# A change to a kernel

A Trainium2 kernel in raw Bass. Each change is traced through the code before it is run; then its result is given, and at the end why.

## The inputs

From the reference program:

~~~python
kernel_name = 'mk_dlrm_tower_d1_rec_r8_9a555a'
~~~

The reference program's inputs, by name, type and shape:

~~~text
r_dense_x: float32 [512, 128]
ids: int32 [512, 26]
tbl_0: float32 [125000, 128]
tbl_1: float32 [1000, 128]
tbl_2: float32 [12500, 128]
tbl_3: float32 [12500, 128]
tbl_4: float32 [1250, 128]
tbl_5: float32 [1000, 128]
tbl_6: float32 [1250, 128]
tbl_7: float32 [12500, 128]
tbl_8: float32 [1000, 128]
tbl_9: float32 [1000, 128]
tbl_10: float32 [1000, 128]
tbl_11: float32 [1250, 128]
tbl_12: float32 [1000, 128]
tbl_13: float32 [1000, 128]
tbl_14: float32 [1000, 128]
tbl_15: float32 [12500, 128]
tbl_16: float32 [1000, 128]
tbl_17: float32 [12500, 128]
tbl_18: float32 [1250, 128]
tbl_19: float32 [1000, 128]
tbl_20: float32 [1250, 128]
tbl_21: float32 [12500, 128]
tbl_22: float32 [12500, 128]
tbl_23: float32 [1250, 128]
tbl_24: float32 [1250, 128]
tbl_25: float32 [1000, 128]
W_top1: float32 [479, 512]
b_top1: float32 [512]
W_top2: float32 [512, 256]
b_top2: float32 [256]
W_top3: float32 [256, 1]
~~~

## The kernel

This version passes the check below.

~~~python
from contextlib import ExitStack
import concourse.bass as bass
from concourse import mybir
P = 128
B = 512
D = 128
NTAB = 26
F = NTAB + 1
DENSE = NTAB
PAIRS = F * (F - 1) // 2
N1, N2 = 512, 256
TILES = B // P
S = 32
SLOTS = P // S
FJ = F - 1
GW = SLOTS * FJ
GM = (SLOTS - 1) * S + FJ
QB = 4
GB = S // QB
BANK = 512
ZC = 3
ZK = PAIRS // ZC
C1, C2 = N1 // P, N2 // P
LOOKUP = [1, 5, 8, 9, 10, 12, 13, 14]
NL = len(LOOKUP)
EARLY = 3
FULL = NL - 1
LATER_T = 2
VOC = 1000
VC = 8
VK = VOC // VC
VM = VK // 16 * 16
ACHUNKS = [2] * (FULL - 1) + [3, 2]
ABEFORE = [sum(ACHUNKS[:_k]) for _k in range(NL + 1)]
VD = 3
RAW = 3
WARM = (4, 15)
ROWB = 3
GATHER = [f for f in range(NTAB) if f not in LOOKUP[:FULL]]
NGA = len(GATHER)
GROUPS = [([DENSE] + GATHER)[_n:min(_n + 4, NGA)] for _n in range(0, NGA, 4)]
GROUPS += [GATHER[-1:]]
NG = len(GROUPS)
def group_of(t, g):
    return [f for f in GROUPS[g] if t < LATER_T or f not in LOOKUP]
def first_tile(k):
    return 0 if k < FULL else LATER_T
AFTER_TABLE = [[] if _k == 0 else [_k - 1] for _k in range(FULL)] + [[]]
BEFORE = sum(AFTER_TABLE, [])[-1] + 1
LATER = list(range(BEFORE, 2 * NG))
LATER_BANKS = [GB * (_k + 1) // (len(LATER) + 1) for _k in range(len(LATER))]
assert NG <= BEFORE
AHEAD = 2
def features_up_to(c):
    return next(n for n in range(F) if n * (2 * F - n - 1) // 2 >= (c + 1) * ZK)
APACK = features_up_to(0)
APACK_MORE = 4
PPACK = 6
DPACK = F - 1 - APACK - APACK_MORE - PPACK
def runs(group):
    out = []
    for k, f in enumerate(group):
        if out and out[-1][1] + out[-1][2] == f:
            out[-1][2] += 1
        else:
            out.append([k, f, 1])
    return out
def build(nc, dense, ids, tables, W1, b1, W2, b2, W3, y):
    fp32 = mybir.dt.float32
    fp32r = mybir.dt.float32r
    u32 = mybir.dt.uint32
    i32 = mybir.dt.int32
    ALU = mybir.AluOpType
    ACT = mybir.ActivationFunctionType
    with ExitStack() as ctx:
        def sb(name, shape, dt=fp32):
            return ctx.enter_context(nc.sbuf_tensor(name, shape, dt))
        def ps(name, shape):
            return ctx.enter_context(nc.psum_tensor(name, shape, fp32))
        def sem(name):
            return ctx.enter_context(nc.semaphore(name))
        ids_sb = sb("ids_sb", [P, TILES, NTAB], i32)
        ids_r = sb("ids_r", [P, TILES, NTAB], fp32r)
        idsT = sb("idsT", [NTAB, B], fp32r)
        rows = sb("rows", [P, ROWB, NGA, D])
        dense_sb = sb("dense_sb", [P, TILES, D])
        ident = sb("ident", [P, P])
        ident_r = sb("ident_r", [P, P], fp32r)
        vnr_i = sb("vnr_i", [P, VC], i32)
        vnr = sb("vnr", [P, VC])
        table_raw = sb("table_raw", [VK, RAW, VC, D])
        table_hi = sb("table_hi", [VK, 2, VC, D], fp32r)
        table_lo = sb("table_lo", [VK, 2, VC, D], fp32r)
        onehot = sb("onehot", [VK, 2, VC, B], fp32r)
        featT = sb("featT", [P, TILES, S, SLOTS, S])
        denseT = sb("denseT", [P, TILES, P])
        gram = sb("gram", [P, 2, FJ, S])
        gramT = sb("gramT", [P, FJ, S])
        away = sb("away", [VK, ACHUNKS[FULL - 1] + ACHUNKS[NL - 1], B])
        z = sb("z", [P, 2, PAIRS])
        zT = sb("zT", [ZK, ZC, 2, P])
        w1z = sb("w1z", [ZK, ZC, N1])
        w1d = sb("w1d", [D, N1])
        w2 = sb("w2", [P, C1, N2])
        w3 = sb("w3", [P, C2])
        b1c = sb("b1c", [P, C1])
        b2c = sb("b2c", [P, C2])
        h1T = sb("h1T", [P, 2, C1, P])
        h2T = sb("h2T", [P, 2, C2, P])
        y_row = sb("y_row", [1, P, TILES])
        ps_tp = [ps(f"ps_tp{i}", [P, 4, P]) for i in range(2)]
        ps_gram = [ps(f"ps_gram{i}", [P, BANK]) for i in range(2)]
        ps_z = ps("ps_z", [P, BANK // P, P])
        ps_h1 = [ps(f"ps_h1{i}", [P, TILES, P]) for i in range(2)]
        last_z = [ps_tp[0][0:ZK, 0, :], ps_z[0:ZK, 1, :], ps_gram[0][0:ZK, 0:P]]
        ps_h2 = [ps("ps_h2", [P, BANK // P, P])] * (TILES - 1) + [ps_tp[1]]
        table_bank = [ps_gram[k % 2] for k in range(FULL)] + [ps_h2[0][:, :, :].rearrange("d t p -> d (t p)")]
        ids_in = sem("ids_in")
        dense_in = sem("dense_in")
        w1_in = sem("w1_in")
        w2_in = sem("w2_in")
        small_in = sem("small_in")
        raw_in = [sem(f"raw_in_{i}") for i in range(RAW)]
        ident_zero = sem("ident_zero")
        ident_ready = sem("ident_ready")
        vnr_ready = sem("vnr_ready")
        rows_in = [[sem(f"rows_in_{t}_{g}") for g in range(NG)] for t in range(TILES)]
        pad_ready = sem("pad_ready")
        rim_ready = sem("rim_ready")
        consts_ready = sem("consts_ready")
        hi_done = sem("hi_done")
        lo_done = sem("lo_done")
        ids_bc = sem("ids_bc")
        idsT_done = sem("idsT_done")
        idsT_ready = sem("idsT_ready")
        onehot_dve = sem("onehot_dve")
        away_done = sem("away_done")
        warm_done = sem("warm_done")
        onehot_act = sem("onehot_act")
        table_done = sem("table_done")
        table_used = sem("table_used")
        group_done = sem("group_done")
        group_used = sem("group_used")
        gram_done = sem("gram_done")
        gram_act = sem("gram_act")
        gram_dve = sem("gram_dve")
        gramT_done = sem("gramT_done")
        z_done = sem("z_done")
        z_pool = sem("z_pool")
        z_act = sem("z_act")
        ztp_done = sem("ztp_done")
        zT_done = sem("zT_done")
        ztp_last = sem("ztp_last")
        zT_first = sem("zT_first")
        h1_done = sem("h1_done")
        h1_relu = sem("h1_relu")
        h2_done = sem("h2_done")
        h2_relu = sem("h2_relu")
        y_done = sem("y_done")
        y_copied = sem("y_copied")
        y_out = sem("y_out")
        block = ctx.enter_context(nc.Block())
        @block.sync
        def _(sp):
            def load_table(k):
                src = tables[LOOKUP[k]].rearrange("(k c) d -> k c d", c=VC)
                if k >= RAW:
                    sp.wait_ge(hi_done, k - RAW + 1)
                    sp.wait_ge(lo_done, k - RAW + 1)
                sp.dma_start(table_raw[0:VM, k % RAW], src[0:VM]).then_inc(raw_in[k % RAW], 16)
                sp.dma_start(table_raw[VM:VK, k % RAW], src[VM:VK]).then_inc(raw_in[k % RAW], 16)
            sp.dma_start(ids_sb[:, :, :], ids.rearrange("(p t) f -> p t f", t=TILES)).then_inc(ids_in, 16)
            for k in range(RAW):
                load_table(k)
            sp.dma_start(dense_sb[:, :, :], dense.rearrange("(p t) d -> p t d", t=TILES)).then_inc(dense_in, 16)
            for k in range(RAW, NL):
                load_table(k)
            sp.dma_start(w1z[:, :, :], W1[0:PAIRS, :].rearrange("(c k) n -> k c n", c=ZC)).then_inc(w1_in, 16)
            sp.dma_start(w1d[:, :], W1[PAIRS:PAIRS + D, :]).then_inc(w1_in, 16)
            sp.dma_start(w2[:, :, :], W2.rearrange("(c p) n -> p c n", p=P)).then_inc(w2_in, 16)
            with nc.allow_non_contiguous_dma(reason="three short vectors laid along the partitions"):
                sp.dma_start(b1c[:, :], b1.rearrange("(c p) -> p c", p=P)).then_inc(small_in, 16)
                sp.dma_start(b2c[:, :], b2.rearrange("(c p) -> p c", p=P)).then_inc(small_in, 16)
                sp.dma_start(w3[:, :], W3.rearrange("(c p) o -> p (c o)", p=P)).then_inc(small_in, 16)
            sp.wait_ge(y_copied, TILES)
            sp.dma_start(y.rearrange("(a b) o -> a (b o)", a=1), y_row[:, :, :].rearrange("a p t -> a (p t)")
                         ).then_inc(y_out, 16)
            sp.wait_ge(y_out, 16)
        @block.gpsimd
        def _(pool):
            nc.gpsimd.memset(ident[:, :], 0.0).then_inc(ident_zero, 1)
            nc.gpsimd.iota(vnr_i[:, :], pattern=[[1, VC]], base=0, channel_multiplier=VC).then_inc(vnr_ready, 1)
            pool.wait_ge(ident_zero, 1)
            nc.gpsimd.affine_select(out=ident[:, :], in_=ident[:, :], compare_op=ALU.not_equal, fill=1.0,
                                    base=0, pattern=[[-1, P]], channel_multiplier=1).then_inc(ident_ready, 1)
            pool.wait_ge(ident_ready, 1)
            nc.gpsimd.memset(gram[P - S:P, :, :, :], 0.0).then_inc(rim_ready, 1)
            pool.wait_ge(ids_in, 16)
            group_nr = {f: g for g, group in enumerate(GROUPS) for f in group}
            for t in range(TILES):
                if t >= ROWB:
                    pool.wait_ge(group_done, NG * (t - ROWB + 1))
                for n, f in enumerate(GATHER):
                    if f not in group_of(t, group_nr[f]):
                        continue
                    pool.indirect_dma_start(
                        out=rows[:, t % ROWB, n, :], out_offset=None, in_=tables[f],
                        in_offset=bass.IndirectOffsetOnAxis(ap=ids_sb[:, t, f:f + 1].bitcast(u32), axis=0),
                    ).then_inc(rows_in[t][group_nr[f]], 16)
            t = TILES - 1
            pool.wait_ge(gramT_done, 2 * (t + 1))
            pool.wait_ge(ztp_done, t - 1)
            for j in range(F - 1 - PPACK, F - 1):
                at = j * (2 * F - j - 1) // 2
                nc.gpsimd.tensor_copy(z[:, t % 2, at:at + F - 1 - j], gramT[:, j, j:FJ]).then_inc(z_pool, 1)
        @block.tensor
        def _(pe):
            def keep_busy(count):
                for _ in range(count):
                    nc.tensor.matmul(ps_z[:, :, :], ident_r[:, :],
                                     ident_r[:, :].rearrange("k (o p) -> k o p", o=1).broadcast_to([P, BANK // P, P]),
                                     start=True, stop=True)
            def broadcast_ids(k):
                f = LOOKUP[k]
                t = first_tile(k)
                if k < EARLY:
                    for t in range(TILES):
                        last = nc.tensor.matmul(ps_h1[k % 2][:, t, :], ids_r[:, t, f:f + 1].broadcast_to([P, P]),
                                                ident_r[:, :], start=True, stop=True)
                else:
                    pe.wait_ge(idsT_ready, 1)
                    last = nc.tensor.matmul(ps_h1[k % 2][0:VK, t:TILES, :].rearrange("k t p -> k (t p)"),
                                            ident_r[0:NTAB, f:f + 1].broadcast_to([NTAB, VK]), idsT[:, t * P:B],
                                            start=True, stop=True)
                last.then_inc(ids_bc, 1)
            def lookup(k):
                if 2 <= k < FULL:
                    pe.wait_ge(table_used, k - 1)
                at = first_tile(k) * P
                pe.wait_ge(hi_done, k + 1)
                pe.wait_ge(lo_done, k + 1)
                for c in range(VC):
                    if c in (0, VD):
                        pe.wait_ge(onehot_dve, 2 * k + c // VD + 1)
                    if c == VD and k + 2 < NL:
                        pe.wait_ge(away_done, ABEFORE[max(k, 1) + 1])
                        broadcast_ids(k + 2)
                    if c >= VC - ACHUNKS[k]:
                        pe.wait_ge(onehot_act, ABEFORE[k + 1] - VC + c + 1)
                    for part in (table_hi, table_lo):
                        last = nc.tensor.matmul(table_bank[k][:, at:B], part[:, k % 2, c, :], onehot[:, k % 2, c, at:B],
                                                start=c == 0 and part is table_hi,
                                                stop=c == VC - 1 and part is table_lo)
                last.then_inc(table_done, 1)
            def transpose_group(n):
                t, g = n // NG, n % NG
                if n >= 2:
                    pe.wait_ge(group_used, n - 1)
                pe.wait_ge(rows_in[t][g], 16 * len([f for f in group_of(t, g) if f != DENSE]))
                for k, f in enumerate(group_of(t, g)):
                    if f == DENSE and t == 0:
                        pe.wait_ge(dense_in, 16)
                    src = dense_sb[:, t, :] if f == DENSE else rows[:, t % ROWB, GATHER.index(f), :]
                    last = nc.tensor.transpose(ps_tp[n % 2][:, k, :], src, ident[:, :])
                last.then_inc(group_done, 1)
            def gram_banks(t, banks):
                if banks[0] == 0:
                    pe.wait_ge(group_used, NG * (t + 1))
                    pe.wait_ge(table_used, FULL if t < LATER_T else NL)
                    if t == 0:
                        pe.wait_ge(pad_ready, 2)
                for g in banks:
                    n = t * GB + g
                    if n >= 2:
                        pe.wait_ge(gram_act, n - 1)
                        pe.wait_ge(gram_dve, n - 1)
                    for k in range(QB):
                        q = g * QB + k
                        last = nc.tensor.matmul(ps_gram[n % 2][0:GM, k * GW:(k + 1) * GW],
                                                featT[:, t, q, :, :].rearrange("d s f -> d (s f)")[:, 1:1 + GM],
                                                featT[:, t, q, :, 0:FJ], start=True, stop=True)
                    last.then_inc(gram_done, 1)
            def transpose_z(t):
                pe.wait_ge(z_done, (F - 1) * (t + 1))
                if t >= 1:
                    pe.wait_ge(zT_done, t)
                for c in range(ZC):
                    last = nc.tensor.transpose(ps_z[0:ZK, c, :], z[:, t % 2, c * ZK:(c + 1) * ZK], ident[:, :])
                last.then_inc(ztp_done, 1)
            def transpose_last_z(c):
                t = TILES - 1
                pe.wait_ge(z_act, APACK if c == 0 else APACK + APACK_MORE)
                if c >= 1:
                    packed = features_up_to(c) - APACK - APACK_MORE
                    pe.wait_ge(z_done, (F - 1) * t + min(packed, DPACK))
                    pe.wait_ge(zT_done, t)
                if c == ZC - 1:
                    pe.wait_ge(z_pool, PPACK)
                nc.tensor.transpose(last_z[c], z[:, t % 2, c * ZK:(c + 1) * ZK], ident[:, :]).then_inc(ztp_last, 1)
            def layer1_last_pairs(c):
                t = TILES - 1
                if c == 0:
                    pe.wait_ge(zT_first, 1)
                else:
                    pe.wait_ge(zT_done, t + c)
                for half in range(2):
                    for n in range(C1 // 2):
                        m = slice((half * C1 // 2 + n) * P, (half * C1 // 2 + n + 1) * P)
                        last = nc.tensor.matmul(ps_h1[half][:, n, :], w1z[:, c, m], zT[:, c, t % 2, :],
                                                start=False, stop=n == C1 // 2 - 1 and c == ZC - 1)
                    if c == ZC - 1:
                        last.then_inc(h1_done, 1)
            def layer1_dense(t, half):
                if t == 0:
                    pe.wait_ge(w1_in, 32)
                else:
                    pe.wait_ge(h1_relu, C1 * (t - 1) + C1 // 2 * (half + 1))
                for n in range(C1 // 2):
                    m = slice((half * C1 // 2 + n) * P, (half * C1 // 2 + n + 1) * P)
                    nc.tensor.matmul(ps_h1[half][:, n, :], w1d[:, m], denseT[:, t, :], start=n == 0, stop=False)
            def layer1(t, half):
                layer1_dense(t, half)
                pe.wait_ge(zT_done, t + 1)
                for n in range(C1 // 2):
                    m = slice((half * C1 // 2 + n) * P, (half * C1 // 2 + n + 1) * P)
                    for c in range(ZC):
                        last = nc.tensor.matmul(ps_h1[half][:, n, :], w1z[:, c, m], zT[:, c, t % 2, :],
                                                start=False, stop=n == C1 // 2 - 1 and c == ZC - 1)
                last.then_inc(h1_done, 1)
            def layer2(t, chunks=range(C1)):
                if t == 0:
                    pe.wait_ge(w2_in, 16)
                elif t < TILES - 1 and chunks[0] == 0:
                    pe.wait_ge(y_copied, t)
                for c in chunks:
                    pe.wait_ge(h1_relu, C1 * t + c + 1)
                    for n in range(C2):
                        last = nc.tensor.matmul(ps_h2[t][:, n, :], w2[:, c, n * P:(n + 1) * P], h1T[:, t % 2, c, :],
                                                start=c == 0 and n == 0, stop=c == C1 - 1 and n == C2 - 1)
                if chunks[-1] == C1 - 1:
                    last.then_inc(h2_done, 1)
            def layer3(t):
                pe.wait_ge(h2_relu, C2 * (t + 1))
                if t == 0:
                    pe.wait_ge(small_in, 48)
                for c in range(C2):
                    last = nc.tensor.matmul(ps_h2[t][0:1, C2, :], w3[:, c:c + 1], h2T[:, t % 2, c, :],
                                            start=c == 0, stop=c == C2 - 1)
                last.then_inc(y_done, 1)
            pe.wait_ge(consts_ready, 2)
            keep_busy(WARM[0])
            pe.wait_ge(consts_ready, 3)
            broadcast_ids(0)
            broadcast_ids(1)
            for t in range(TILES):
                last = nc.tensor.matmul(ps_h2[0][0:NTAB, t, :], ids_r[:, t, :], ident_r[:, :], start=True, stop=True)
            last.then_inc(idsT_done, 1)
            keep_busy(WARM[1])
            pe.wait_ge(ident_ready, 1)
            for k in range(NL):
                lookup(k)
                for n in AFTER_TABLE[k]:
                    transpose_group(n)
            at = 0
            for bank, n in zip(LATER_BANKS, LATER):
                gram_banks(0, range(at, bank))
                transpose_group(n)
                at = bank
            gram_banks(0, range(at, GB))
            gram_banks(1, range(0, 4))
            transpose_group(2 * NG)
            gram_banks(1, range(4, GB))
            transpose_z(0)
            transpose_group(2 * NG + 1)
            for t in range(2, TILES):
                for half in range(2):
                    layer1(t - 2, half)
                transpose_group(NG * t + AHEAD)
                transpose_z(t - 1)
                if t < TILES - 1:
                    transpose_group(NG * t + AHEAD + 1)
                    transpose_group(NG * t + AHEAD + 2)
                    layer2(t - 2, range(0, 2))
                    transpose_group(NG * t + NG - 1)
                    layer2(t - 2, range(2, C1))
                else:
                    layer2(t - 2)
                    layer1(t - 1, 0)
                    transpose_group(NG * t + AHEAD + 1)
                    layer3(t - 2)
                    layer1(t - 1, 1)
                    transpose_group(NG * t + AHEAD + 2)
                    transpose_group(NG * t + NG - 1)
                    layer2(t - 1, range(0, 2))
                gram_banks(t, range(0, 4))
                if t < TILES - 1:
                    layer3(t - 2)
                    transpose_group(NG * (t + 1))
                gram_banks(t, range(4, GB))
                if t < TILES - 1:
                    transpose_group(NG * (t + 1) + 1)
            t = TILES - 1
            for half in range(2):
                layer1_dense(t, half)
            layer2(t - 1, range(2, C1))
            transpose_last_z(0)
            transpose_last_z(1)
            layer1_last_pairs(0)
            transpose_last_z(2)
            layer1_last_pairs(1)
            layer1_last_pairs(2)
            layer2(t)
            layer3(t - 1)
            layer3(t)
        @block.scalar
        def _(act):
            def split_hi(k):
                act.wait_ge(raw_in[k % RAW], 32 * (k // RAW + 1))
                if k >= 2:
                    act.wait_ge(table_done, k - 1)
                nc.scalar.copy(table_hi[:, k % 2], table_raw[:, k % RAW]).then_inc(hi_done, 1)
            def away_at(k):
                return 0 if k % 2 == (FULL - 1) % 2 else ACHUNKS[FULL - 1]
            def write_away(k):
                act.wait_ge(ids_bc, k + 1)
                if k == 0:
                    act.wait_ge(onehot_dve, 2)
                if k >= 2:
                    act.wait_ge(onehot_act, ABEFORE[k - 1])
                t = first_tile(k)
                for a in range(ACHUNKS[k]):
                    c = VC - ACHUNKS[k] + a
                    nc.scalar.activation(away[:, away_at(k) + a, t * P:B],
                                         ps_h1[k % 2][0:VK, t:TILES, :].rearrange("k t p -> k (t p)"),
                                         ACT.Abs, scale=-1.0, bias=vnr[0:VK, c:c + 1]
                                         ).then_inc(away_done, 1)
            def write_onehot(k):
                if k >= 2:
                    act.wait_ge(table_done, k - 1)
                for a in range(ACHUNKS[k]):
                    act.wait_ge(away_done, ABEFORE[2] if k == 0 else ABEFORE[k] + a + 1)
                    at = first_tile(k) * P
                    nc.scalar.activation(onehot[:, k % 2, VC - ACHUNKS[k] + a, at:B], away[:, away_at(k) + a, at:B], ACT.Relu,
                                         scale=-1.0, bias=1.0).then_inc(onehot_act, 1)
            def copy_table(k):
                f = LOOKUP[k]
                act.wait_ge(table_done, k + 1)
                t = first_tile(k)
                nc.scalar.copy(featT[:, t:TILES, :, :, f].rearrange("d t q s -> d t s q"),
                               table_bank[k][:, t * P:B].rearrange("d (t s q) -> d t s q", s=SLOTS, q=S)
                               ).then_inc(table_used, 1)
            def copy_group(n):
                t, g = n // NG, n % NG
                act.wait_ge(group_done, n + 1)
                if DENSE in GROUPS[g]:
                    nc.scalar.copy(denseT[:, t, :], ps_tp[n % 2][:, GROUPS[g].index(DENSE), :])
                for k, f, m in runs(group_of(t, g)):
                    last = nc.scalar.copy(featT[:, t, :, :, f:f + m].rearrange("d q s f -> d f s q"),
                                          ps_tp[n % 2][:, k:k + m, :].rearrange("d f (s q) -> d f s q", q=S))
                last.then_inc(group_used, 1)
            def copy_gram(t, banks):
                if t >= 2:
                    act.wait_ge(gramT_done, 2 * (t - 1))
                for g in banks:
                    n = t * GB + g
                    act.wait_ge(gram_done, n + 1)
                    for s in (0, 1):
                        src = ps_gram[n % 2][s * S:(s + 1) * S, 0:QB * GW].rearrange(
                            "i (q s j) -> i s j q", q=QB, s=SLOTS)[:, s]
                        last = nc.scalar.copy(gram[s * S:(s + 1) * S, t % 2, :, g * QB:(g + 1) * QB], src)
                    last.then_inc(gram_act, 1)
            def pack_pairs(t, features):
                act.wait_ge(gramT_done, 2 * t + (1 if features[0] == 0 else 2))
                act.wait_ge(ztp_done, t - 1)
                for j in features:
                    at = j * (2 * F - j - 1) // 2
                    nc.scalar.copy(z[:, t % 2, at:at + F - 1 - j], gramT[:, j, j:FJ]).then_inc(z_act, 1)
            def relu1(t, half):
                if t == 0:
                    act.wait_ge(small_in, 48)
                act.wait_ge(h1_done, 2 * t + half + 1)
                for n in range(half * C1 // 2, (half + 1) * C1 // 2):
                    nc.scalar.activation(h1T[:, t % 2, n, :], ps_h1[n // 2][:, n % 2, :], ACT.Relu,
                                         bias=b1c[:, n:n + 1]).then_inc(h1_relu, 1)
            def relu2(t):
                act.wait_ge(h2_done, t + 1)
                for n in range(C2):
                    nc.scalar.activation(h2T[:, t % 2, n, :], ps_h2[t][:, n, :], ACT.Relu,
                                         bias=b2c[:, n:n + 1]).then_inc(h2_relu, 1)
            act.wait_ge(consts_ready, 1)
            nc.scalar.activation(away[:, 0, 0:VC], vnr[0:VK, :], ACT.Abs).then_inc(warm_done, 1)
            act.wait_ge(warm_done, 1)
            act.wait_ge(pad_ready, 1)
            nc.scalar.copy(featT[:, TILES // 2:TILES, :, 0:SLOTS - 1, F:S],
                           featT[:, 0:TILES // 2, :, 0:SLOTS - 1, F:S]).then_inc(pad_ready, 1)
            act.wait_ge(consts_ready, 3)
            split_hi(0)
            write_away(1)
            split_hi(1)
            write_away(0)
            write_onehot(0)
            for k in range(1, NL):
                write_onehot(k)
                if k == 1:
                    act.wait_ge(idsT_done, 1)
                    nc.scalar.copy(idsT[:, :], ps_h2[0][0:NTAB, :, :].rearrange("f t p -> f (t p)")
                                   ).then_inc(idsT_ready, 1)
                if k + 1 < NL:
                    write_away(k + 1)
                    split_hi(k + 1)
                copy_table(k - 1)
                for n in AFTER_TABLE[k - 1]:
                    copy_group(n)
            copy_table(NL - 1)
            for n in AFTER_TABLE[NL - 1]:
                copy_group(n)
            at = 0
            for bank, n in zip(LATER_BANKS, LATER):
                copy_gram(0, range(at, bank))
                copy_group(n)
                at = bank
            copy_gram(0, range(at, GB))
            copy_gram(1, range(0, 4))
            copy_group(2 * NG)
            copy_gram(1, range(4, GB))
            copy_group(2 * NG + 1)
            for t in range(2, TILES):
                for half in range(2):
                    relu1(t - 2, half)
                copy_group(NG * t + AHEAD)
                if t == TILES - 1:
                    relu2(t - 2)
                    relu1(t - 1, 0)
                copy_group(NG * t + AHEAD + 1)
                if t == TILES - 1:
                    relu1(t - 1, 1)
                for g in range(AHEAD + 2, NG):
                    copy_group(NG * t + g)
                if t < TILES - 1:
                    relu2(t - 2)
                copy_gram(t, range(0, 4))
                if t < TILES - 1:
                    copy_group(NG * (t + 1))
                copy_gram(t, range(4, GB))
                if t < TILES - 1:
                    copy_group(NG * (t + 1) + 1)
            t = TILES - 1
            pack_pairs(t, range(APACK))
            pack_pairs(t, range(APACK, APACK + APACK_MORE))
            act.wait_ge(ztp_last, 1)
            act.wait_ge(h1_done, 2 * (t - 1))
            nc.scalar.copy(zT[:, 0, t % 2, :], last_z[0]).then_inc(zT_first, 1)
            relu2(t - 1)
            relu1(t, 0)
            relu1(t, 1)
            relu2(t)
        @block.vector
        def _(dve):
            def split_lo(k):
                dve.wait_ge(hi_done, k + 1)
                if k >= 2:
                    dve.wait_ge(table_done, k - 1)
                nc.vector.tensor_tensor(table_lo[:, k % 2], table_raw[:, k % RAW], table_hi[:, k % 2].bitcast(fp32),
                                        ALU.subtract).then_inc(lo_done, 1)
            def write_onehot(k, starts):
                if k == 0:
                    dve.wait_ge(ids_bc, 1)
                else:
                    dve.wait_ge(away_done, ABEFORE[k + 1] if k >= 2 else ACHUNKS[1])
                if k >= 2:
                    dve.wait_ge(table_done, k - 1)
                t = first_tile(k)
                for c in starts:
                    end = VD if c == 0 else VC - ACHUNKS[k]
                    part = [VK, end - c, B - t * P]
                    nc.vector.tensor_tensor(
                        onehot[:, k % 2, c:end, t * P:B],
                        ps_h1[k % 2][0:VK, t:TILES, :].rearrange("k t (o p) -> k o (t p)", o=1).broadcast_to(part),
                        vnr[0:VK, c:end].rearrange("k (c o) -> k c o", o=1).broadcast_to(part),
                        ALU.is_equal).then_inc(onehot_dve, 1)
            def copy_gram(t, banks):
                for g in banks:
                    n = t * GB + g
                    dve.wait_ge(gram_done, n + 1)
                    if g == 0 and t >= 2:
                        dve.wait_ge(gramT_done, 2 * (t - 1))
                    if n == 0:
                        dve.wait_ge(rim_ready, 1)
                    for s in (2, 3):
                        rows_of = slice(s * S, min((s + 1) * S, GM))
                        src = ps_gram[n % 2][rows_of, 0:QB * GW].rearrange(
                            "i (q s j) -> i s j q", q=QB, s=SLOTS)[:, s]
                        last = nc.vector.tensor_copy(gram[rows_of, t % 2, :, g * QB:(g + 1) * QB], src)
                    last.then_inc(gram_dve, 1)
            def transpose_gram(t, part):
                low, high = (0, APACK) if part == 0 else (APACK, FJ)
                dve.wait_ge(gram_act, (t + 1) * GB)
                dve.wait_ge(gram_dve, (t + 1) * GB)
                if t >= 1:
                    dve.wait_ge(z_done, (F - 1) * t)
                nc.vector.transpose(gramT[:, low:high, :].rearrange("b j i -> b (j i)"),
                                    gram[:, t % 2, low:high, :].rearrange("p j q -> p (j q)")).then_inc(gramT_done, 1)
            def pack_pairs(t, features):
                dve.wait_ge(gramT_done, 2 * (t + 1))
                if t >= 2:
                    dve.wait_ge(ztp_done, t - 1)
                for j in features:
                    at = j * (2 * F - j - 1) // 2
                    nc.vector.tensor_copy(z[:, t % 2, at:at + F - 1 - j], gramT[:, j, j:FJ]).then_inc(z_done, 1)
            def copy_zT(t):
                dve.wait_ge(ztp_done, t + 1)
                if t >= 2:
                    dve.wait_ge(h1_done, 2 * (t - 1))
                nc.vector.tensor_copy(zT[:, :, t % 2, :], ps_z[0:ZK, 0:ZC, :]).then_inc(zT_done, 1)
            def copy_last_zT(c):
                t = TILES - 1
                dve.wait_ge(ztp_last, c + 1)
                dve.wait_ge(h1_done, 2 * (t - 1))
                nc.vector.tensor_copy(zT[:, c, t % 2, :], last_z[c]).then_inc(zT_done, 1)
            def copy_y(t):
                dve.wait_ge(y_done, t + 1)
                nc.vector.tensor_copy(y_row[:, :, t], ps_h2[t][0:1, C2, :]).then_inc(y_copied, 1)
            dve.wait_ge(vnr_ready, 1)
            nc.vector.tensor_copy(vnr[:, :], vnr_i[:, :]).then_inc(consts_ready, 1)
            dve.wait_ge(ident_ready, 1)
            nc.vector.tensor_copy(ident_r[:, :], ident[:, :]).then_inc(consts_ready, 1)
            nc.vector.memset(featT[:, 0:TILES // 2, :, 0:SLOTS - 1, F:S], 0.0).then_inc(pad_ready, 1)
            dve.wait_ge(ids_in, 16)
            nc.vector.tensor_copy(ids_r[:, :, :], ids_sb[:, :, :]).then_inc(consts_ready, 1)
            dve.wait_ge(consts_ready, 3)
            write_onehot(0, [0, VD])
            split_lo(0)
            for k in range(1, NL):
                write_onehot(k, [0])
                split_lo(k)
                write_onehot(k, [VD])
            copy_gram(0, range(GB))
            transpose_gram(0, 0)
            copy_gram(1, range(0, 1))
            transpose_gram(0, 1)
            copy_gram(1, range(1, 2))
            pack_pairs(0, range(0, 8))
            copy_gram(1, range(2, 3))
            pack_pairs(0, range(8, 17))
            copy_gram(1, range(3, 4))
            pack_pairs(0, range(17, F - 1))
            copy_gram(1, range(4, GB))
            copy_zT(0)
            for part in range(2):
                transpose_gram(1, part)
            pack_pairs(1, range(F - 1))
            for t in range(2, TILES):
                copy_zT(t - 1)
                if t == TILES - 1:
                    copy_y(t - 2)
                copy_gram(t, range(0, 5))
                if t < TILES - 1:
                    copy_y(t - 2)
                copy_gram(t, range(5, GB))
                for part in range(2):
                    transpose_gram(t, part)
                pack_pairs(t, range(F - 1) if t < TILES - 1 else range(APACK + APACK_MORE, F - 1 - PPACK))
            copy_last_zT(1)
            copy_last_zT(2)
            copy_y(TILES - 2)
            copy_y(TILES - 1)
_INS = ["r_dense_x", "ids"] + [f"tbl_{i}" for i in range(NTAB)] + ["W_top1", "b_top1", "W_top2", "b_top2", "W_top3"]
def kernel(**inputs):
    import numpy as _np
    import concourse.bacc as _bacc
    from concourse import mybir as _mybir
    from concourse.bass_utils import run_bass_kernel_spmd as _run
    nc = _bacc.Bacc("TRN2", target_bir_lowering=False, num_devices=1)
    arrays, aps = {}, []
    for name in _INS:
        a = _np.ascontiguousarray(inputs[name])
        arrays[f"in_{name}"] = a
        aps.append(nc.dram_tensor(f"in_{name}", a.shape, _mybir.dt.from_np(a.dtype), kind="ExternalInput").ap())
    y = nc.dram_tensor("out_y", (B, 1), _mybir.dt.float32, kind="ExternalOutput").ap()
    dense, ids = aps[0:2]
    W1, b1, W2, b2, W3 = aps[2 + NTAB:]
    build(nc, dense, ids, aps[2:2 + NTAB], W1, b1, W2, b2, W3, y)
    r = _run(nc, [arrays], core_ids=[0])
    return r.results[0]["out_y"]
~~~

## The check

Each version is built for the chip and then run in the instruction-level simulator with its race detector on. The run must end, and the outputs must be finite and agree with the reference within bounds. A version can fail by a data race, a semaphore race, a deadlock, NaN or inf, wrong values, a read of memory that it has not written, or a refusal by the build. The simulator fills memory that was never written with NaN and refuses most reads of bytes that still belong to an earlier tile.

## Change 1, to the kernel above

~~~diff
--- before.py
+++ after.py
@@ -23,7 +23,6 @@
 C1, C2 = N1 // P, N2 // P
 LOOKUP = [1, 5, 8, 9, 10, 12, 13, 14]
 NL = len(LOOKUP)
-EARLY = 3
 FULL = NL - 1
 LATER_T = 2
 VOC = 1000
@@ -34,12 +33,12 @@
 ABEFORE = [sum(ACHUNKS[:_k]) for _k in range(NL + 1)]
 VD = 3
 RAW = 3
-WARM = (4, 15)
+WARM = 8
+IDB = 3
 ROWB = 3
 GATHER = [f for f in range(NTAB) if f not in LOOKUP[:FULL]]
 NGA = len(GATHER)
-GROUPS = [([DENSE] + GATHER)[_n:min(_n + 4, NGA)] for _n in range(0, NGA, 4)]
-GROUPS += [GATHER[-1:]]
+GROUPS = [GATHER[_n:_n + 4] for _n in range(0, NGA, 4)]
 NG = len(GROUPS)
 def group_of(t, g):
     return [f for f in GROUPS[g] if t < LATER_T or f not in LOOKUP]
@@ -65,7 +64,7 @@
         else:
             out.append([k, f, 1])
     return out
-def build(nc, dense, ids, tables, W1, b1, W2, b2, W3, y):
+def build(nc, denseT_in, ids, idsT_in, tables, W1, b1, W2, b2, W3, y):
     fp32 = mybir.dt.float32
     fp32r = mybir.dt.float32r
     u32 = mybir.dt.uint32
@@ -80,10 +79,8 @@
         def sem(name):
             return ctx.enter_context(nc.semaphore(name))
         ids_sb = sb("ids_sb", [P, TILES, NTAB], i32)
-        ids_r = sb("ids_r", [P, TILES, NTAB], fp32r)
-        idsT = sb("idsT", [NTAB, B], fp32r)
+        ids_bc = sb("ids_bc", [P, IDB, B], i32)
         rows = sb("rows", [P, ROWB, NGA, D])
-        dense_sb = sb("dense_sb", [P, TILES, D])
         ident = sb("ident", [P, P])
         ident_r = sb("ident_r", [P, P], fp32r)
         vnr_i = sb("vnr_i", [P, VC], i32)
@@ -111,12 +108,14 @@
         ps_tp = [ps(f"ps_tp{i}", [P, 4, P]) for i in range(2)]
         ps_gram = [ps(f"ps_gram{i}", [P, BANK]) for i in range(2)]
         ps_z = ps("ps_z", [P, BANK // P, P])
+        vnr_ps = ps_z[0:VK, ZC, 0:VC]
         ps_h1 = [ps(f"ps_h1{i}", [P, TILES, P]) for i in range(2)]
         last_z = [ps_tp[0][0:ZK, 0, :], ps_z[0:ZK, 1, :], ps_gram[0][0:ZK, 0:P]]
         ps_h2 = [ps("ps_h2", [P, BANK // P, P])] * (TILES - 1) + [ps_tp[1]]
         table_bank = [ps_gram[k % 2] for k in range(FULL)] + [ps_h2[0][:, :, :].rearrange("d t p -> d (t p)")]
         ids_in = sem("ids_in")
         dense_in = sem("dense_in")
+        dense_used = sem("dense_used")
         w1_in = sem("w1_in")
         w2_in = sem("w2_in")
         small_in = sem("small_in")
@@ -124,15 +123,14 @@
         ident_zero = sem("ident_zero")
         ident_ready = sem("ident_ready")
         vnr_ready = sem("vnr_ready")
+        vnr_copied = sem("vnr_copied")
         rows_in = [[sem(f"rows_in_{t}_{g}") for g in range(NG)] for t in range(TILES)]
         pad_ready = sem("pad_ready")
         rim_ready = sem("rim_ready")
         consts_ready = sem("consts_ready")
         hi_done = sem("hi_done")
         lo_done = sem("lo_done")
-        ids_bc = sem("ids_bc")
-        idsT_done = sem("idsT_done")
-        idsT_ready = sem("idsT_ready")
+        bc_in = [sem(f"bc_in_{i}") for i in range(IDB)]
         onehot_dve = sem("onehot_dve")
         away_done = sem("away_done")
         warm_done = sem("warm_done")
@@ -169,11 +167,19 @@
                     sp.wait_ge(lo_done, k - RAW + 1)
                 sp.dma_start(table_raw[0:VM, k % RAW], src[0:VM]).then_inc(raw_in[k % RAW], 16)
                 sp.dma_start(table_raw[VM:VK, k % RAW], src[VM:VK]).then_inc(raw_in[k % RAW], 16)
-            sp.dma_start(ids_sb[:, :, :], ids.rearrange("(p t) f -> p t f", t=TILES)).then_inc(ids_in, 16)
-            for k in range(RAW):
-                load_table(k)
-            sp.dma_start(dense_sb[:, :, :], dense.rearrange("(p t) d -> p t d", t=TILES)).then_inc(dense_in, 16)
+            def spread_ids(k):
+                if k >= IDB:
+                    sp.wait_ge(onehot_dve, 2 * (k - IDB + 1))
+                    sp.wait_ge(away_done, ABEFORE[k - IDB + 1])
+                sp.dma_start(ids_bc[:, k % IDB, :], idsT_in[LOOKUP[k]:LOOKUP[k] + 1, :].broadcast_to([P, B])
+                             ).then_inc(bc_in[k % IDB], 16)
+            load_table(0)
+            load_table(1)
+            spread_ids(2)
+            sp.dma_start(denseT[:, :, :], denseT_in.rearrange("d (t p) -> d t p", p=P)).then_inc(dense_in, 16)
+            load_table(2)
             for k in range(RAW, NL):
+                spread_ids(k)
                 load_table(k)
             sp.dma_start(w1z[:, :, :], W1[0:PAIRS, :].rearrange("(c k) n -> k c n", c=ZC)).then_inc(w1_in, 16)
             sp.dma_start(w1d[:, :], W1[PAIRS:PAIRS + D, :]).then_inc(w1_in, 16)
@@ -217,56 +223,38 @@
         def _(pe):
             def keep_busy(count):
                 for _ in range(count):
-                    nc.tensor.matmul(ps_z[:, :, :], ident_r[:, :],
-                                     ident_r[:, :].rearrange("k (o p) -> k o p", o=1).broadcast_to([P, BANK // P, P]),
+                    nc.tensor.matmul(ps_z[:, 0:ZC, :], ident_r[:, :],
+                                     ident_r[:, :].rearrange("k (o p) -> k o p", o=1).broadcast_to([P, ZC, P]),
                                      start=True, stop=True)
-            def broadcast_ids(k):
-                f = LOOKUP[k]
-                t = first_tile(k)
-                if k < EARLY:
-                    for t in range(TILES):
-                        last = nc.tensor.matmul(ps_h1[k % 2][:, t, :], ids_r[:, t, f:f + 1].broadcast_to([P, P]),
-                                                ident_r[:, :], start=True, stop=True)
-                else:
-                    pe.wait_ge(idsT_ready, 1)
-                    last = nc.tensor.matmul(ps_h1[k % 2][0:VK, t:TILES, :].rearrange("k t p -> k (t p)"),
-                                            ident_r[0:NTAB, f:f + 1].broadcast_to([NTAB, VK]), idsT[:, t * P:B],
-                                            start=True, stop=True)
-                last.then_inc(ids_bc, 1)
             def lookup(k):
                 if 2 <= k < FULL:
                     pe.wait_ge(table_used, k - 1)
                 at = first_tile(k) * P
                 pe.wait_ge(hi_done, k + 1)
-                pe.wait_ge(lo_done, k + 1)
-                for c in range(VC):
-                    if c in (0, VD):
+                for n in range(2 * VC):
+                    part, c = (n // VC, n % VC) if k == 0 else (n % 2, n // 2)
+                    if c in (0, VD) and part == 0:
                         pe.wait_ge(onehot_dve, 2 * k + c // VD + 1)
-                    if c == VD and k + 2 < NL:
-                        pe.wait_ge(away_done, ABEFORE[max(k, 1) + 1])
-                        broadcast_ids(k + 2)
-                    if c >= VC - ACHUNKS[k]:
+                    if c >= VC - ACHUNKS[k] and part == 0:
                         pe.wait_ge(onehot_act, ABEFORE[k + 1] - VC + c + 1)
-                    for part in (table_hi, table_lo):
-                        last = nc.tensor.matmul(table_bank[k][:, at:B], part[:, k % 2, c, :], onehot[:, k % 2, c, at:B],
-                                                start=c == 0 and part is table_hi,
-                                                stop=c == VC - 1 and part is table_lo)
+                    if part == 1 and (n == VC or n == 1):
+                        pe.wait_ge(lo_done, k + 1)
+                    last = nc.tensor.matmul(table_bank[k][:, at:B], (table_hi, table_lo)[part][:, k % 2, c, :],
+                                            onehot[:, k % 2, c, at:B], start=n == 0, stop=n == 2 * VC - 1)
                 last.then_inc(table_done, 1)
             def transpose_group(n):
                 t, g = n // NG, n % NG
                 if n >= 2:
                     pe.wait_ge(group_used, n - 1)
-                pe.wait_ge(rows_in[t][g], 16 * len([f for f in group_of(t, g) if f != DENSE]))
+                pe.wait_ge(rows_in[t][g], 16 * len(group_of(t, g)))
                 for k, f in enumerate(group_of(t, g)):
-                    if f == DENSE and t == 0:
-                        pe.wait_ge(dense_in, 16)
-                    src = dense_sb[:, t, :] if f == DENSE else rows[:, t % ROWB, GATHER.index(f), :]
-                    last = nc.tensor.transpose(ps_tp[n % 2][:, k, :], src, ident[:, :])
+                    last = nc.tensor.transpose(ps_tp[n % 2][:, k, :], rows[:, t % ROWB, GATHER.index(f), :], ident[:, :])
                 last.then_inc(group_done, 1)
             def gram_banks(t, banks):
                 if banks[0] == 0:
                     pe.wait_ge(group_used, NG * (t + 1))
                     pe.wait_ge(table_used, FULL if t < LATER_T else NL)
+                    pe.wait_ge(dense_used, 1)
                     if t == 0:
                         pe.wait_ge(pad_ready, 2)
                 for g in banks:
@@ -348,14 +336,7 @@
                                             start=c == 0, stop=c == C2 - 1)
                 last.then_inc(y_done, 1)
             pe.wait_ge(consts_ready, 2)
-            keep_busy(WARM[0])
-            pe.wait_ge(consts_ready, 3)
-            broadcast_ids(0)
-            broadcast_ids(1)
-            for t in range(TILES):
-                last = nc.tensor.matmul(ps_h2[0][0:NTAB, t, :], ids_r[:, t, :], ident_r[:, :], start=True, stop=True)
-            last.then_inc(idsT_done, 1)
-            keep_busy(WARM[1])
+            keep_busy(WARM)
             pe.wait_ge(ident_ready, 1)
             for k in range(NL):
                 lookup(k)
@@ -379,7 +360,6 @@
                 transpose_z(t - 1)
                 if t < TILES - 1:
                     transpose_group(NG * t + AHEAD + 1)
-                    transpose_group(NG * t + AHEAD + 2)
                     layer2(t - 2, range(0, 2))
                     transpose_group(NG * t + NG - 1)
                     layer2(t - 2, range(2, C1))
@@ -389,7 +369,6 @@
                     transpose_group(NG * t + AHEAD + 1)
                     layer3(t - 2)
                     layer1(t - 1, 1)
-                    transpose_group(NG * t + AHEAD + 2)
                     transpose_group(NG * t + NG - 1)
                     layer2(t - 1, range(0, 2))
                 gram_banks(t, range(0, 4))
@@ -422,23 +401,20 @@
             def away_at(k):
                 return 0 if k % 2 == (FULL - 1) % 2 else ACHUNKS[FULL - 1]
             def write_away(k):
-                act.wait_ge(ids_bc, k + 1)
-                if k == 0:
-                    act.wait_ge(onehot_dve, 2)
+                act.wait_ge(bc_in[k % IDB], 16 * (k // IDB + 1))
                 if k >= 2:
                     act.wait_ge(onehot_act, ABEFORE[k - 1])
                 t = first_tile(k)
                 for a in range(ACHUNKS[k]):
                     c = VC - ACHUNKS[k] + a
                     nc.scalar.activation(away[:, away_at(k) + a, t * P:B],
-                                         ps_h1[k % 2][0:VK, t:TILES, :].rearrange("k t p -> k (t p)"),
-                                         ACT.Abs, scale=-1.0, bias=vnr[0:VK, c:c + 1]
+                                         ids_bc[0:VK, k % IDB, t * P:B], ACT.Abs, scale=-1.0, bias=vnr[0:VK, c:c + 1]
                                          ).then_inc(away_done, 1)
             def write_onehot(k):
                 if k >= 2:
                     act.wait_ge(table_done, k - 1)
                 for a in range(ACHUNKS[k]):
-                    act.wait_ge(away_done, ABEFORE[2] if k == 0 else ABEFORE[k] + a + 1)
+                    act.wait_ge(away_done, ABEFORE[k] + a + 1)
                     at = first_tile(k) * P
                     nc.scalar.activation(onehot[:, k % 2, VC - ACHUNKS[k] + a, at:B], away[:, away_at(k) + a, at:B], ACT.Relu,
                                          scale=-1.0, bias=1.0).then_inc(onehot_act, 1)
@@ -452,8 +428,6 @@
             def copy_group(n):
                 t, g = n // NG, n % NG
                 act.wait_ge(group_done, n + 1)
-                if DENSE in GROUPS[g]:
-                    nc.scalar.copy(denseT[:, t, :], ps_tp[n % 2][:, GROUPS[g].index(DENSE), :])
                 for k, f, m in runs(group_of(t, g)):
                     last = nc.scalar.copy(featT[:, t, :, :, f:f + m].rearrange("d q s f -> d f s q"),
                                           ps_tp[n % 2][:, k:k + m, :].rearrange("d f (s q) -> d f s q", q=S))
@@ -487,24 +461,29 @@
                 for n in range(C2):
                     nc.scalar.activation(h2T[:, t % 2, n, :], ps_h2[t][:, n, :], ACT.Relu,
                                          bias=b2c[:, n:n + 1]).then_inc(h2_relu, 1)
+            def copy_dense():
+                act.wait_ge(dense_in, 16)
+                nc.scalar.copy(featT[:, :, :, :, DENSE].rearrange("d t q s -> d t s q"),
+                               denseT[:, :, :].rearrange("d t (s q) -> d t s q", q=S)).then_inc(dense_used, 1)
+            act.dma_start(ids_sb[:, :, :], ids.rearrange("(p t) f -> p t f", t=TILES)).then_inc(ids_in, 16)
+            for k in range(2):
+                act.dma_start(ids_bc[:, k, :], idsT_in[LOOKUP[k]:LOOKUP[k] + 1, :].broadcast_to([P, B])
+                              ).then_inc(bc_in[k], 16)
             act.wait_ge(consts_ready, 1)
             nc.scalar.activation(away[:, 0, 0:VC], vnr[0:VK, :], ACT.Abs).then_inc(warm_done, 1)
             act.wait_ge(warm_done, 1)
             act.wait_ge(pad_ready, 1)
             nc.scalar.copy(featT[:, TILES // 2:TILES, :, 0:SLOTS - 1, F:S],
                            featT[:, 0:TILES // 2, :, 0:SLOTS - 1, F:S]).then_inc(pad_ready, 1)
-            act.wait_ge(consts_ready, 3)
+            write_away(0)
+            write_onehot(0)
             split_hi(0)
             write_away(1)
             split_hi(1)
-            write_away(0)
-            write_onehot(0)
             for k in range(1, NL):
                 write_onehot(k)
                 if k == 1:
-                    act.wait_ge(idsT_done, 1)
-                    nc.scalar.copy(idsT[:, :], ps_h2[0][0:NTAB, :, :].rearrange("f t p -> f (t p)")
-                                   ).then_inc(idsT_ready, 1)
+                    copy_dense()
                 if k + 1 < NL:
                     write_away(k + 1)
                     split_hi(k + 1)
@@ -563,10 +542,7 @@
                 nc.vector.tensor_tensor(table_lo[:, k % 2], table_raw[:, k % RAW], table_hi[:, k % 2].bitcast(fp32),
                                         ALU.subtract).then_inc(lo_done, 1)
             def write_onehot(k, starts):
-                if k == 0:
-                    dve.wait_ge(ids_bc, 1)
-                else:
-                    dve.wait_ge(away_done, ABEFORE[k + 1] if k >= 2 else ACHUNKS[1])
+                dve.wait_ge(bc_in[k % IDB], 16 * (k // IDB + 1))
                 if k >= 2:
                     dve.wait_ge(table_done, k - 1)
                 t = first_tile(k)
@@ -575,8 +551,8 @@
                     part = [VK, end - c, B - t * P]
                     nc.vector.tensor_tensor(
                         onehot[:, k % 2, c:end, t * P:B],
-                        ps_h1[k % 2][0:VK, t:TILES, :].rearrange("k t (o p) -> k o (t p)", o=1).broadcast_to(part),
-                        vnr[0:VK, c:end].rearrange("k (c o) -> k c o", o=1).broadcast_to(part),
+                        ids_bc[0:VK, k % IDB, t * P:B].rearrange("k (o b) -> k o b", o=1).broadcast_to(part),
+                        vnr_ps[:, c:end].rearrange("k (c o) -> k c o", o=1).broadcast_to(part),
                         ALU.is_equal).then_inc(onehot_dve, 1)
             def copy_gram(t, banks):
                 for g in banks:
@@ -622,12 +598,11 @@
                 nc.vector.tensor_copy(y_row[:, :, t], ps_h2[t][0:1, C2, :]).then_inc(y_copied, 1)
             dve.wait_ge(vnr_ready, 1)
             nc.vector.tensor_copy(vnr[:, :], vnr_i[:, :]).then_inc(consts_ready, 1)
+            nc.vector.tensor_copy(vnr_ps, vnr_i[0:VK, :]).then_inc(vnr_copied, 1)
             dve.wait_ge(ident_ready, 1)
             nc.vector.tensor_copy(ident_r[:, :], ident[:, :]).then_inc(consts_ready, 1)
             nc.vector.memset(featT[:, 0:TILES // 2, :, 0:SLOTS - 1, F:S], 0.0).then_inc(pad_ready, 1)
-            dve.wait_ge(ids_in, 16)
-            nc.vector.tensor_copy(ids_r[:, :, :], ids_sb[:, :, :]).then_inc(consts_ready, 1)
-            dve.wait_ge(consts_ready, 3)
+            dve.wait_ge(vnr_copied, 1)
             write_onehot(0, [0, VD])
             split_lo(0)
             for k in range(1, NL):
@@ -664,12 +639,14 @@
             copy_last_zT(2)
             copy_y(TILES - 2)
             copy_y(TILES - 1)
-_INS = ["r_dense_x", "ids"] + [f"tbl_{i}" for i in range(NTAB)] + ["W_top1", "b_top1", "W_top2", "b_top2", "W_top3"]
+_INS = ["denseT", "ids", "idsT"] + [f"tbl_{i}" for i in range(NTAB)] + ["W_top1", "b_top1", "W_top2", "b_top2", "W_top3"]
 def kernel(**inputs):
     import numpy as _np
     import concourse.bacc as _bacc
     from concourse import mybir as _mybir
     from concourse.bass_utils import run_bass_kernel_spmd as _run
+    inputs["denseT"] = inputs["r_dense_x"].reshape(P, TILES, D).transpose(2, 1, 0).reshape(D, B)
+    inputs["idsT"] = inputs["ids"].reshape(P, TILES, NTAB).transpose(2, 1, 0).reshape(NTAB, B)
     nc = _bacc.Bacc("TRN2", target_bir_lowering=False, num_devices=1)
     arrays, aps = {}, []
     for name in _INS:
@@ -677,8 +654,8 @@
         arrays[f"in_{name}"] = a
         aps.append(nc.dram_tensor(f"in_{name}", a.shape, _mybir.dt.from_np(a.dtype), kind="ExternalInput").ap())
     y = nc.dram_tensor("out_y", (B, 1), _mybir.dt.float32, kind="ExternalOutput").ap()
-    dense, ids = aps[0:2]
-    W1, b1, W2, b2, W3 = aps[2 + NTAB:]
-    build(nc, dense, ids, aps[2:2 + NTAB], W1, b1, W2, b2, W3, y)
+    denseT, ids, idsT = aps[0:3]
+    W1, b1, W2, b2, W3 = aps[3 + NTAB:]
+    build(nc, denseT, ids, idsT, aps[3:3 + NTAB], W1, b1, W2, b2, W3, y)
     r = _run(nc, [arrays], core_ids=[0])
     return r.results[0]["out_y"]
~~~

### Trace

1. The hunks, in order.
- Constants: `EARLY` goes, `WARM` becomes 8, `IDB = 3` arrives, and `GROUPS` no longer holds DENSE.
- `build` takes `denseT_in` and `idsT_in`.
- Buffers: `ids_r`, `idsT` and `dense_sb` go. `ids_bc` [128, 3, 512] i32 arrives, and `vnr_ps` is a view of bank `ps_z`, slot 3.
- Semaphores: `dense_used`, `vnr_copied` and `bc_in[3]` are added. The old `ids_bc`, `idsT_done` and `idsT_ready` go.
- SP: `spread_ids` is added, and dense is loaded straight into `denseT`.
- PE: `keep_busy` covers `0:ZC`, `broadcast_ids` goes, `lookup` is reordered, and one group per tile goes.
- ACT: it issues three DMAs, has new first-table code, and gains `copy_dense`.
- DVE: one-hots are made from `ids_bc` and `vnr_ps`.
- Host: `denseT` and `idsT` are prepared.

2. Do the group counts still fit?
- `NGA` = 26 − 7 = 19, so the groups are 4, 4, 4, 4, 3 and `NG` = 5.
- `BEFORE` = 6 and the assert holds. `LATER` = 6..9 and `LATER_BANKS` = 1, 3, 4, 6.
- Tile 0 is groups 0–4, tile 1 is 5–9, and 10 and 11 follow. In the t=2 trip PE does 12, 13, 14, then 15 and 16. In t=3 it does 17, 18, 19.
- ACT copies 12, 13, then `range(4, 5)`, which is 14, so each group appears once on both sides.
- `gram_banks(0)` waits for `group_used` 5, `gram_banks(1)` for 10 and the last for 20. All are reached by earlier copies on ACT.
- Group 18 lies in `ps_tp[0]` and group 19 in `ps_tp[1]`. Both are copied before `last_z` and `ps_h2[3]` reuse those banks, because of the wait for 20.

3. Does each row arrive before its transpose? `rows_in[t][g]` receives 16 per gathered feature, and the wait is `16 * len(group_of(t, g))`. For t ≥ 2, feature 14 is dropped from both. Pool's reuse wait at t=3 is `group_done` 5, the end of tile 0, so the count agrees.

4. Who writes the dense feature?
- `copy_dense` fills `featT[..., 26]` for every tile and increments `dense_used`. `gram_banks` waits on it, so columns 0..26 are written before the gram.
- The host layout is [d, t, p], equal to the old transpose of `dense_sb[p, t, d]`.
- `layer1_dense` reads `denseT` after PE has met `dense_used`, which follows `dense_in`.
- The pad copy touches columns 27..31 only, so there is no overlap.

5. Can an `ids_bc` slot be overwritten early?
- Slot 0 takes k=0, 3, 6. `spread_ids(3)` waits for `onehot_dve` 2 and `away_done` 2, which are both readers of k=0.
- `spread_ids(5)` waits for `onehot_dve` 6 and `ABEFORE[3]` = 6, the readers of k=2. `spread_ids(7)` waits for 10 and `ABEFORE[5]` = 10, the readers of k=4.
- `bc_in[0]` reaches 16, then 32 only after the first waits have passed, so no wait is met by a different transfer.

6. Does the new SP order deadlock? `spread_ids(3)` needs table 0's DVE and ACT work, which needs only ACT's own DMA and `vnr`. `spread_ids(6)` needs k=3, whose rows were queued earlier. ACT does `write_away(k+1)` before `split_hi(k+1)`, and SP sends ids before the table in the same order. No cycle forms.

7. `lookup` by hand.
- For k=0, n=0..7 are hi parts and n=8..15 are lo parts. The lo wait is at n=8, start at n=0, stop at n=15.
- For k=1, n=1 is the first lo part and waits for `lo_done` 2.
- At c=3, `onehot_dve` is 2k + 2. At k=0, c=6 needs `onehot_act` 1. For k=6, c=5 needs 15 − 8 + 6 = 13 after 12 earlier.
- Reuse of `ps_gram` still waits on `table_used`. The accumulation is correct.

8. `away` slots: even k starts at 0 and odd k at 3, with five in all. `write_away(0)` follows `warm_done`; `write_away(2)` waits for `onehot_act` 2, after `write_onehot(0)`. The counts run in order.

9. Space, in bytes per partition. The large items are `featT` 65536, `onehot` 32768, `rows` 29184, the three table buffers 28672, `away` 10240, `gram` and `gramT` 9984. The ids buffers take 6560, the weights 12288 and the rest 17240, making 212472. The limit is about 208 KiB, or about 212800. It fits with about 300 bytes left, and rounding a few short vectors to 32 bytes does not consume that.

10. Are the new operands legal? `vnr_ps` is fp32, written by VectorE at a 4-byte dtype. The tensor_tensor has one PSUM input and one SBUF input, within the one-PSUM-input rule in the Trainium skill's page "PSUM — Partial Sum Buffer". GpSimd does not touch it. ACT reads i32 ids from SBUF and the values stay below 1000, exact in fp32.

11. Is `vnr_ps` safe beside `keep_busy`?
- The bank `ps_z` is [128, 4, 128] fp32, which is 2048 bytes, exactly one bank. `vnr_ps = ps_z[0:VK, ZC, 0:VC]` is its slot 3, partitions 0–124, while `keep_busy` writes `ps_z[:, 0:ZC, :]`. The bytes are disjoint, but bank and all four quadrants are shared.
- The DVE write of `vnr_ps` precedes `ident_r`'s `consts_ready` increment on the same queue, so PE's `pe.wait_ge(consts_ready, 2)` comes after that write.
- Then PE runs eight 384-column matmuls, while DVE runs the pad memset, waits for `vnr_copied` 1 and `bc_in[0]` 16, and reads `vnr_ps` in `write_onehot(0, [0, VD])`.
- Neither wait comes from PE. `keep_busy` increments nothing, and PE's first increment is `table_done`. So the read and the matmul writes have no order.

12. Does timing keep them apart? Cold, 384 columns cost about 320 ns, so eight matmuls last about 2.6 µs after `consts_ready` 2. The memset is 2·32·3·5 = 960 elements, about 1 µs. The ids DMA costs roughly 2 µs from kernel start. The one-hot therefore plausibly begins inside the burst. The same PSUM page says a TensorE write with a VectorE read in one bank and quadrant collides even at disjoint columns, and calls for a semaphore by bank.

13. Are later uses of that bank clear? `transpose_z(0)` waits for `z_done`, after every `write_onehot` on DVE, so only the warm-up is exposed. The page "TensorE: Matmul & The Clock Gate" gives the per-column pace used in step 12 and supplies no cross-engine order.

14. Weighing: grouping, ids slots, tables, dense and space close. One fault remains: `write_onehot(0)` reads bank `ps_z` while the warm-up matmuls write it, with no semaphore between them. The forecast is a PSUM bank conflict reported as a race. The doubt is whether the detector compares banks or only bytes; by bytes alone the version would pass.

Verdict before the run: it fails with a data race (chance of passing: 40 in 100).

### Result

The version failed with a data race.

~~~text
PsumBankConflict: PSUM bank conflict (core 0): DVE READ(ps_z) and the earlier PE WRITE(ps_z) both use PSUM bank 4, partitions 0-31, and nothing orders them: the earlier instruction is PE instruction #8 and engine DVE is only synchronized with PE instructions through #0.
Prior Instruction I-356 :  PE Matmult out=[dt.float32@ps_z_set:[[512, 128], [1, 384]]] in=[dt.float32r@ident_r_set:[[128, 128], [0, 3], [1, 128]], dt.float32r@ident_r_set:[[128, 128], [1, 128]]] start_tensor_calc=True stop_tensor_calc=True tile_size=(128, 128) tile_position=(0, 0) 
Current Instruction I-1359 : DVE TensorTensor wait:S[bc_in_0]>=16 out=[dt.float32r@onehot_set:[[8192, 125], [1, 1536]]] in=[dt.int32@ids_bc_set:[[1536, 125], [0, 3], [1, 512]], dt.float32@ps_z_set+384:[[512, 125], [1, 3], [0, 512]]] op=AluOpType.is_equal  update:S[onehot_dve]++1
~~~

## Why change 1 failed

Another version passed the same check. Against the failing version:

~~~diff
--- before.py
+++ after.py
@@ -108,8 +108,8 @@
         ps_tp = [ps(f"ps_tp{i}", [P, 4, P]) for i in range(2)]
         ps_gram = [ps(f"ps_gram{i}", [P, BANK]) for i in range(2)]
         ps_z = ps("ps_z", [P, BANK // P, P])
-        vnr_ps = ps_z[0:VK, ZC, 0:VC]
         ps_h1 = [ps(f"ps_h1{i}", [P, TILES, P]) for i in range(2)]
+        vnr_ps = ps_h1[1][0:VK, 0, 0:VC]
         last_z = [ps_tp[0][0:ZK, 0, :], ps_z[0:ZK, 1, :], ps_gram[0][0:ZK, 0:P]]
         ps_h2 = [ps("ps_h2", [P, BANK // P, P])] * (TILES - 1) + [ps_tp[1]]
         table_bank = [ps_gram[k % 2] for k in range(FULL)] + [ps_h2[0][:, :, :].rearrange("d t p -> d (t p)")]
~~~

The change puts `vnr_ps = ps_z[0:VK, ZC, 0:VC]` in the same PSUM bank that the warm-up writes. `keep_busy` was narrowed to `ps_z[:, 0:ZC, :]`, which makes the bytes disjoint: the message shows the write covering 384 columns from offset 0 and the read starting at offset 384. The bank is shared all the same, and the partitions overlap.

DVE writes `vnr_ps` before the increment that meets PE's `pe.wait_ge(consts_ready, 2)`, so that write is ordered. The read is not. `write_onehot(0, [0, VD])` waits for `vnr_copied` and `bc_in[0]`, which a DVE copy and an ACT-issued DMA increment, and `keep_busy` increments nothing. The message states that DVE is synchronized with PE only through #0, while the write is #8.

The repair's `vnr_ps = ps_h1[1][0:VK, 0, 0:VC]` moves the constants to another bank. PE first writes that bank in `layer1_dense(0, 1)`, behind `zT_done` in `layer1(0, 0)`, which DVE increments after all its one-hots. This is a cure.

The PSUM page says a TensorE write with a VectorE read on one bank and quadrant collides even at disjoint columns, raises `PSUM_COLLISION` and can return wrong data. A chip would be harmed whenever the two overlap in time; not run.

The trace in hindsight. The forecast was right. Step 11 decided it: the bytes differ, the bank does not, and "`keep_busy` increments nothing". Step 14's doubt, "whether the detector compares banks or only bytes", is settled by the message: banks.

Step 6's "SP sends ids before the table in the same order" holds for every k whose ids SP sends, which is k = 2 on; the ids for 0 and 1 go on ACT's queue. Step 6 is too narrow in "needs only ACT's own DMA and `vnr`": DVE's `write_onehot(0, [0, VD])` also stands behind `ident_ready`, and ACT's `write_away(0)` behind `pad_ready`. Neither of these depends on SP, so no cycle follows.

Step 12's durations are a guess about timing; the missing order in step 11 suffices without them.

To carry over. When a constant is parked in an unused slice of a PSUM bank, check that each engine's accesses to the whole bank and its 32-partition quadrants are ordered by semaphores, since disjoint columns give no protection.
